# A change to a kernel

A Trainium2 kernel in raw Bass. Each change is traced through the code before it is run; then its result is given, and at the end why.

## The inputs

From the reference program:

~~~python
kernel_name = 'mk_rec_standalone_d1_rec_r8_06926e'
_drawn_inputs = setup_inputs
def setup_inputs(seed: int=0):
    np.random.seed(seed)
    _w = jnp.asarray
    def _rec_inputs():
        import jax
        import jax.numpy as jnp
        _rk = jax.random.key(seed)
        r_inputs = -0.000292821 + 1.00034 * jax.random.normal(jax.random.fold_in(_rk, 1), (1024, 32, 64), jnp.float32)
        return r_inputs
    r_inputs = _rec_inputs()
    def _L0_rec_setup():
        import jax, jax.numpy as jnp
        import numpy as np
        B, F_SIZE, DIM = (256, 32, 64)
        LAYER_SIZES = (128, 128)
        def _cin_forward(inputs, Ws, bs):
            batch, _, dim = inputs.shape
            x0 = inputs
            h = inputs
            finals = []
            n_layers = len(Ws)
            for i in range(n_layers):
                H = h.shape[1]
                M = x0.shape[1]
                z = jnp.einsum('bhd,bmd->bhmd', h, x0).reshape(batch, H * M, dim)
                out = jnp.einsum('bcd,oc->bod', z, Ws[i]) + bs[i][None, :, None]
                out = jax.nn.relu(out)
                size = Ws[i].shape[0]
                if i != n_layers - 1:
                    h = out[:, :size // 2, :]
                    finals.append(out[:, size // 2:, :])
                else:
                    finals.append(out)
            result = jnp.concatenate(finals, axis=1)
            return jnp.sum(result, axis=-1)
        key = jax.random.key(seed)
        k1, k2, k3 = jax.random.split(key, 3)
        inputs = jax.random.normal(k1, (B, F_SIZE, DIM), dtype=jnp.float32)
        W0 = jax.random.normal(k2, (128, F_SIZE * F_SIZE), dtype=jnp.float32) * 0.03
        b0 = jnp.zeros((128,), dtype=jnp.float32)
        W1 = jax.random.normal(k3, (128, 64 * F_SIZE), dtype=jnp.float32) * 0.03
        b1 = jnp.zeros((128,), dtype=jnp.float32)
        return {'inputs': inputs, 'W0': W0, 'b0': b0, 'W1': W1, 'b1': b1}
    _L0_rec_all = _L0_rec_setup()
    _L0_rec_in = {k: v for k, v in _L0_rec_all.items() if k in ('W0', 'b0', 'W1', 'b1')}
    del _L0_rec_all
    return {'r_inputs': r_inputs, 'L0_rec_W0': _L0_rec_in['W0'], 'L0_rec_b0': _L0_rec_in['b0'], 'L0_rec_W1': _L0_rec_in['W1'], 'L0_rec_b1': _L0_rec_in['b1']}
def setup_inputs(seed=0):
    import zlib
    import numpy as np
    out = dict(_drawn_inputs(seed))
    spreads = {'L0_rec_b0': (0.0, 0.1), 'L0_rec_b1': (0.0, 0.1)}
    factors = {}
    for name, (base, spread) in spreads.items():
        noise = np.random.default_rng([zlib.crc32(name.encode()), seed]).standard_normal(out[name].shape)
        drawn = base * np.exp(spread * noise) if base else spread * noise
        out[name] = jnp.asarray(drawn.astype(out[name].dtype))
    for name, factor in factors.items():
        out[name] = (out[name] * factor).astype(out[name].dtype)
    return out
~~~

## The kernel

This version passes the check below.

~~~python
from contextlib import ExitStack
import concourse.bass as bass
from concourse import mybir
F32 = mybir.dt.float32
F32R = mybir.dt.float32r
ALU = mybir.AluOpType
ACT = mybir.ActivationFunctionType
AX_X = mybir.AxisListType.X
P = 128
N = 512
DIM = 64
BPC = N // DIM
BODY = 4
RING = 4
GPC = 5
LOADS = 5
def past(count, n):
    return not isinstance(count, int) or count >= n
def build(nc, xT, w0, w0swap, w1, wuv, sel, b0, b1, outT):
    S = xT.shape[1]
    CHUNKS = S // N
    BATCH = S // DIM
    assert CHUNKS % BODY == 0 and (BODY * GPC) % RING == 0
    with ExitStack() as ctx:
        def sb(name, shape, dt=F32):
            return ctx.enter_context(nc.sbuf_tensor(name, shape, dt))
        def sem(name):
            return ctx.enter_context(nc.semaphore(name))
        q = sb("q", [P, BODY, 4, N])
        a = sb("a", [P, BODY, N])
        uv = sb("uv", [P, BODY, 2, N])
        z = sb("z", [P, RING, 4, N])
        zuv = sb("zuv", [P, 2, N])
        w0_sb = sb("w0_sb", [P, 4, P])
        w0s_sb = sb("w0s_sb", [P, 4, P])
        w1_sb = sb("w1_sb", [P, 16, P])
        wuv_sb = sb("wuv_sb", [P, P])
        sel_sb = sb("sel_sb", [P, 4, P])
        selr = sb("selr", [P, 4, P], F32R)
        b0_sb = sb("b0_sb", [P, 1])
        b1_sb = sb("b1_sb", [P, 1])
        r0 = sb("r0", [P, 2, N])
        hs = sb("hs", [P, 2, N], F32R)
        r1 = sb("r1", [P, 2, N])
        sum0 = sb("sum0", [P, BATCH])
        sum1 = sb("sum1", [P, BATCH])
        p_ps = ctx.enter_context(nc.psum_tensor("p_ps", [P, 4, N], F32))
        out0 = ctx.enter_context(nc.psum_tensor("out0", [P, 2, N], F32))
        out1 = ctx.enter_context(nc.psum_tensor("out1", [P, 2, N], F32))
        weights_loaded = sem("weights_loaded")
        x_loaded = [sem(f"x_loaded{s}") for s in range(BODY)]
        w_ready = sem("w_ready")
        sel_ready = sem("sel_ready")
        z_ready = sem("z_ready")
        zuv_ready = sem("zuv_ready")
        group_done = sem("group_done")
        layer0_done = sem("layer0_done")
        r0_ready = sem("r0_ready")
        hh_ready = sem("hh_ready")
        hl_ready = sem("hl_ready")
        p_ready = sem("p_ready")
        r1_ready = sem("r1_ready")
        sum0_ready = sem("sum0_ready")
        sum1_ready = sem("sum1_ready")
        stored = sem("stored")
        block = ctx.enter_context(nc.Block())
        def x_rows(pattern, row, c):
            return bass.AP(xT.tensor, row * S + c * N, [[st * S, n] for st, n in pattern] + [[1, N]])
        def run(eng, chunk):
            for c in range(BODY):
                chunk(c, c)
            with eng.Fori(BODY, CHUNKS - BODY, BODY) as base:
                for k in range(BODY):
                    chunk(base + k, k)
            for k in range(BODY):
                chunk(CHUNKS - BODY + k, k)
        def group1(c, j):
            return c * GPC + 2 + j - (isinstance(c, int) and c == CHUNKS - 1)
        def slot1(c, k, j):
            return (k * GPC + 2 + j - (isinstance(c, int) and c == CHUNKS - 1)) % RING
        def visit(c):
            return c // BODY + 1
        @block.sync
        def _(sp):
            def load(c, k):
                if past(c, BODY):
                    sp.wait_ge(z_ready, (c - BODY) * GPC + 6)
                sp.dma_start(q[:, k], x_rows([(0, 16), (4, 8), (1, 4)], 0, c)).then_inc(x_loaded[k], 16)
                sp.dma_start(a[0:96, k], x_rows([(4, 3), (1, 4), (4, 8)], 4, c)).then_inc(x_loaded[k], 16)
                sp.dma_start(a[96:128, k], x_rows([(1, 4), (4, 8)], 44, c)).then_inc(x_loaded[k], 16)
                sp.dma_start(uv[:, k, 0], x_rows([(0, 8), (1, 16)], 0, c)).then_inc(x_loaded[k], 16)
                sp.dma_start(uv[:, k, 1], x_rows([(0, 2), (1, 64)], 76, c)).then_inc(x_loaded[k], 16)
            run(sp, load)
            sp.wait_ge(sum0_ready, CHUNKS)
            sp.wait_ge(sum1_ready, CHUNKS)
            sp.dma_start(outT[0:64, :], sum0[64:128, :]).then_inc(stored, 16)
            sp.dma_start(outT[64:192, :], sum1[:, :]).then_inc(stored, 16)
            sp.wait_ge(stored, 32)
        @block.scalar
        def _(act):
            for dst, src in ((w0_sb, w0), (w0s_sb, w0swap), (w1_sb, w1), (wuv_sb, wuv), (sel_sb, sel), (b0_sb, b0), (b1_sb, b1)):
                act.dma_start(dst[:], src).then_inc(weights_loaded, 16)
            act.wait_ge(weights_loaded, 7 * 16)
            nc.scalar.activation(selr[:], sel_sb[:], ACT.Copy).then_inc(sel_ready, 1)
            def relu0(c, k):
                act.wait_ge(layer0_done, c + 1)
                if past(c, 2):
                    act.wait_ge(sum0_ready, c - 1)
                    act.wait_ge(hl_ready, c - 1)
                    act.wait_ge(p_ready, c - 1)
                nc.scalar.activation(r0[:, k % 2], out0[:, k % 2], ACT.Relu, bias=b0_sb[:]).then_inc(r0_ready, 1)
                nc.scalar.activation(hs[0:64, k % 2], out0[0:64, k % 2], ACT.Relu, bias=b0_sb[0:64]).then_inc(hh_ready, 1)
            def relu1(c, k):
                act.wait_ge(group_done, group1(c, 3) + 1)
                if past(c, 2):
                    act.wait_ge(sum1_ready, c - 1)
                nc.scalar.activation(r1[:, k % 2], out1[:, k % 2], ACT.Relu, bias=b1_sb[:]).then_inc(r1_ready, 1)
            relu0(0, 0)
            def chunk(c, k):
                if past(c, 1):
                    relu1(c - 1, (k - 1) % BODY)
                if not (isinstance(c, int) and c + 1 >= CHUNKS):
                    relu0(c + 1, (k + 1) % BODY)
            run(act, chunk)
            relu1(CHUNKS - 1, BODY - 1)
        @block.vector
        def _(dve):
            dve.wait_ge(weights_loaded, 7 * 16)
            nc.vector.tensor_tensor(w0_sb[:], w0_sb[:], w0s_sb[:], ALU.add).then_inc(w_ready, 1)
            def products0(c, k, g, slot):
                dve.wait_ge(x_loaded[k], 16 * LOADS * visit(c))
                if past(g, RING):
                    dve.wait_ge(group_done, g - RING + 1)
                nc.vector.tensor_tensor(z[:, slot], a[:, k].unsqueeze(1).to_broadcast([P, 4, N]), q[:, k], ALU.mult).then_inc(z_ready, 1)
                if past(c, 2):
                    dve.wait_ge(layer0_done, c - 1)
                nc.vector.tensor_tensor(zuv[:, k % 2], uv[:, k, 0], uv[:, k, 1], ALU.mult).then_inc(zuv_ready, 1)
            def products1(c, k, j, g, slot):
                if j == 0:
                    dve.wait_ge(p_ready, c + 1)
                if past(g, RING):
                    dve.wait_ge(group_done, g - RING + 1)
                nc.vector.tensor_tensor(z[:, slot], p_ps[:], q[:, k, j].unsqueeze(1).to_broadcast([P, 4, N]), ALU.mult).then_inc(z_ready, 1)
            def low_h(c, k):
                dve.wait_ge(r0_ready, c + 1)
                dve.wait_ge(hh_ready, c + 1)
                nc.vector.tensor_tensor(hs[64:128, k % 2], r0[0:64, k % 2], hs[0:64, k % 2].bitcast(F32), ALU.subtract).then_inc(hl_ready, 1)
            def sums0(c, k):
                nc.vector.tensor_reduce(sum0[64:128, bass.ds(c * BPC, BPC)], r0[64:128, k % 2].rearrange("p (b d) -> p b d", d=DIM), AX_X, ALU.add).then_inc(sum0_ready, 1)
            def sums1(c, k):
                dve.wait_ge(r1_ready, c + 1)
                nc.vector.tensor_reduce(sum1[:, bass.ds(c * BPC, BPC)], r1[:, k % 2].rearrange("p (b d) -> p b d", d=DIM), AX_X, ALU.add).then_inc(sum1_ready, 1)
            products0(0, 0, 0, 0)
            products0(1, 1, 1, 1)
            low_h(0, 0)
            sums0(0, 0)
            def chunk(c, k):
                for j in range(4):
                    products1(c, k, j, group1(c, j), slot1(c, k, j))
                    if j == 2 and not (isinstance(c, int) and c + 1 >= CHUNKS):
                        low_h(c + 1, (k + 1) % BODY)
                if not (isinstance(c, int) and c + 1 >= CHUNKS):
                    sums0(c + 1, (k + 1) % BODY)
                if past(c, 1):
                    sums1(c - 1, (k - 1) % BODY)
                if not (isinstance(c, int) and c + 2 >= CHUNKS):
                    products0(c + 2, (k + 2) % BODY, c * GPC + 6, (k * GPC + 6) % RING)
            run(dve, chunk)
            sums1(CHUNKS - 1, BODY - 1)
        @block.tensor
        def _(pe):
            pe.wait_ge(w_ready, 1)
            pe.wait_ge(sel_ready, 1)
            def contract0(c, k, g, slot):
                if past(c, 2):
                    pe.wait_ge(r0_ready, c - 1)
                    pe.wait_ge(hh_ready, c - 1)
                pe.wait_ge(z_ready, g + 1)
                for j in range(4):
                    last = nc.tensor.matmul(out0[:, k % 2], w0_sb[:, j], z[:, slot, j], start=j == 0, stop=False)
                last.then_inc(group_done, 1)
                pe.wait_ge(zuv_ready, c + 1)
                nc.tensor.matmul(out0[:, k % 2], wuv_sb[0:64], zuv[0:64, k % 2], start=False, stop=True).then_inc(layer0_done, 1)
            def contract1(c, k, j, g, slot):
                if j == 0 and past(c, 2):
                    pe.wait_ge(r1_ready, c - 1)
                pe.wait_ge(z_ready, g + 1)
                for i in range(4):
                    last = nc.tensor.matmul(out1[:, k % 2], w1_sb[:, 4 * j + i], z[:, slot, i], start=j + i == 0, stop=j + i == 6)
                last.then_inc(group_done, 1)
            def select(c, k):
                pe.wait_ge(hl_ready, c + 1)
                pe.wait_ge(hh_ready, c + 1)
                if past(c, 1):
                    pe.wait_ge(z_ready, c * GPC + 1)
                for i in range(4):
                    last = nc.tensor.matmul(p_ps[:, i], selr[:, i], hs[:, k % 2], start=True, stop=True)
                last.then_inc(p_ready, 1)
            contract0(0, 0, 0, 0)
            contract0(1, 1, 1, 1)
            select(0, 0)
            def chunk(c, k):
                for j in range(4):
                    contract1(c, k, j, group1(c, j), slot1(c, k, j))
                    if j == 1 and not (isinstance(c, int) and c + 1 >= CHUNKS):
                        select(c + 1, (k + 1) % BODY)
                if not (isinstance(c, int) and c + 2 >= CHUNKS):
                    contract0(c + 2, (k + 2) % BODY, c * GPC + 6, (k * GPC + 6) % RING)
            run(pe, chunk)
def kernel(r_inputs, L0_rec_W0, L0_rec_b0, L0_rec_W1, L0_rec_b1):
    import numpy as np
    import concourse.bacc as bacc
    from concourse.bass_utils import run_bass_kernel_spmd
    x = np.asarray(r_inputs)
    B, M, D = x.shape
    xT = np.ascontiguousarray(np.transpose(x, (1, 0, 2))).reshape(M, B * D)
    f = np.arange(16)
    xT = np.concatenate([xT, xT[0:12], xT[16:32], xT[16:32]] + [xT[4 * (f // 4) + e] for e in range(4)], axis=0)
    s, i, mb = (t.reshape(-1) for t in np.meshgrid(np.arange(4), np.arange(4), np.arange(8), indexing="ij"))
    block = np.where(s < 3, (mb + s + 1) % 8, 4 + mb % 4)
    fa = 4 * block + i
    w0t = np.ascontiguousarray(np.asarray(L0_rec_W0).T)
    w0t = np.concatenate([w0t, np.zeros((1, 128), w0t.dtype)], axis=0)
    fq = 4 * mb[:, None] + np.arange(4)[None, :]
    w0 = w0t[fa[:, None] * 32 + fq]
    w0swap = w0t[np.where((block != mb)[:, None], fq * 32 + fa[:, None], 1024)]
    wuv = np.concatenate([w0t[f * 32 + 4 * (f // 4) + e] for e in range(4)], axis=0)
    wuv = np.concatenate([wuv, wuv], axis=0)
    w1 = np.asarray(L0_rec_W1).reshape(128, 16, 4, 8, 4).transpose(1, 3, 4, 2, 0).reshape(128, 16, 128)
    sel = np.zeros((128, 4, 128), np.float32)
    r = np.arange(128)
    for ii in range(4):
        sel[4 * (r // 8) + ii, ii, r] = 1
        sel[64 + 4 * (r // 8) + ii, ii, r] = 1
    arrays = {"xT": xT, "w0": w0, "w0swap": w0swap, "w1": w1, "wuv": wuv, "sel": sel,
              "b0": np.asarray(L0_rec_b0).reshape(128, 1), "b1": np.asarray(L0_rec_b1).reshape(128, 1)}
    arrays = {n: np.ascontiguousarray(v) for n, v in arrays.items()}
    nc = bacc.Bacc("TRN2", target_bir_lowering=False, num_devices=1)
    args = [nc.dram_tensor(n, v.shape, mybir.dt.from_np(v.dtype), kind="ExternalInput").ap() for n, v in arrays.items()]
    outT = nc.dram_tensor("outT", (192, B), F32, kind="ExternalOutput").ap()
    build(nc, *args, outT)
    res = run_bass_kernel_spmd(nc, [arrays], core_ids=[0])
    return np.ascontiguousarray(res.results[0]["outT"].T)
~~~

## The check

Each version is built for the chip and then run in the instruction-level simulator with its race detector on. The run must end, and the outputs must be finite and agree with the reference within bounds. A version can fail by a data race, a semaphore race, a deadlock, NaN or inf, wrong values, a read of memory that it has not written, or a refusal by the build. The simulator fills memory that was never written with NaN and refuses most reads of bytes that still belong to an earlier tile.

## Change 1, to the kernel above

~~~diff
--- before.py
+++ after.py
@@ -13,10 +13,18 @@
 BODY = 4
 RING = 4
 GPC = 5
-LOADS = 5
+LOADS = 7
+BY_POOL = (3, 3, 2, 3, 2)
+BY_DVE = (0, 0, 0, 0, 2)
+SPLIT = tuple(p + d for p, d in zip(BY_POOL, BY_DVE))
+NATIVE1 = [4 * j + n for j in range(4) for n in range(SPLIT[j], 4)]
+PAIRS = 40
+COPY1, COPY2, COPY3 = [(0, 0, 40)], [(40, 0, 24), (104, 24, 16)], [(64, 0, 40)]
+UVP = 3 * PAIRS
+ROW_BLOCKS, ROW_OPPOSITE, ROW_PAIRS = 4, 44, 76
 def past(count, n):
     return not isinstance(count, int) or count >= n
-def build(nc, xT, w0, w0swap, w1, wuv, sel, b0, b1, outT):
+def build(nc, xT, w0, w0swap, w1, sel, takes, b0, b1, outT):
     S = xT.shape[1]
     CHUNKS = S // N
     BATCH = S // DIM
@@ -24,35 +32,57 @@
     with ExitStack() as ctx:
         def sb(name, shape, dt=F32):
             return ctx.enter_context(nc.sbuf_tensor(name, shape, dt))
+        def ps(name, shape):
+            return ctx.enter_context(nc.psum_tensor(name, shape, F32))
         def sem(name):
             return ctx.enter_context(nc.semaphore(name))
         q = sb("q", [P, BODY, 4, N])
-        a = sb("a", [P, BODY, N])
-        uv = sb("uv", [P, BODY, 2, N])
+        auv = sb("auv", [P, 2, 3, N])
         z = sb("z", [P, RING, 4, N])
-        zuv = sb("zuv", [P, 2, N])
-        w0_sb = sb("w0_sb", [P, 4, P])
-        w0s_sb = sb("w0s_sb", [P, 4, P])
-        w1_sb = sb("w1_sb", [P, 16, P])
-        wuv_sb = sb("wuv_sb", [P, P])
-        sel_sb = sb("sel_sb", [P, 4, P])
+        zh = sb("zh", [P, RING, 4, N], F32R)
+        zl = sb("zl", [P, RING, 4, N], F32R)
+        zuv = sb("zuv", [P, N], F32R)
+        staged_w1 = z[:, RING - 2].rearrange("p s n -> p (s n)").rearrange("p (s o) -> p s o", o=P)
+        staged = z[:, RING - 1].rearrange("p s n -> p (s n)").rearrange("p (s o) -> p s o", o=P)
+        staged_w0, staged_w0swap, staged_sel = staged[:, 0:5], staged[:, 5:10], staged[:, 10:14]
+        w0f = sb("w0f", [P, 5, P])
+        w0h = sb("w0h", [P, 5, P], F32R)
+        w0l = sb("w0l", [P, 5, P], F32R)
+        wuv_low = sb("wuv_low", [P, P])
+        wuv = sb("wuv", [P, P], F32R)
+        w1f = sb("w1f", [P, max(1, len(NATIVE1)), P])
+        w1h = sb("w1h", [P, 16, P], F32R)
+        w1l = sb("w1l", [P, 16, P], F32R)
         selr = sb("selr", [P, 4, P], F32R)
+        takes_sb = sb("takes_sb", [P, 2])
         b0_sb = sb("b0_sb", [P, 1])
         b1_sb = sb("b1_sb", [P, 1])
-        r0 = sb("r0", [P, 2, N])
         hs = sb("hs", [P, 2, N], F32R)
-        r1 = sb("r1", [P, 2, N])
+        r1 = sb("r1", [P, N])
         sum0 = sb("sum0", [P, BATCH])
         sum1 = sb("sum1", [P, BATCH])
-        p_ps = ctx.enter_context(nc.psum_tensor("p_ps", [P, 4, N], F32))
-        out0 = ctx.enter_context(nc.psum_tensor("out0", [P, 2, N], F32))
-        out1 = ctx.enter_context(nc.psum_tensor("out1", [P, 2, N], F32))
-        weights_loaded = sem("weights_loaded")
+        p_ps = ps("p_ps", [P, 4, N])
+        au_ps = ps("au_ps", [P, 2, N])
+        out0 = ps("out0", [P, N])
+        out1 = ps("out1", [P, N])
+        w0_loaded = sem("w0_loaded")
+        w1_loaded = sem("w1_loaded")
+        pad_ready = sem("pad_ready")
         x_loaded = [sem(f"x_loaded{s}") for s in range(BODY)]
-        w_ready = sem("w_ready")
-        sel_ready = sem("sel_ready")
+        w0f_ready = sem("w0f_ready")
+        w0h_ready = sem("w0h_ready")
+        w0l_ready = sem("w0l_ready")
+        selr_ready = sem("selr_ready")
+        w1h_ready = sem("w1h_ready")
+        w1l_ready = sem("w1l_ready")
+        au_ready = sem("au_ready")
         z_ready = sem("z_ready")
-        zuv_ready = sem("zuv_ready")
+        zh_ready = sem("zh_ready")
+        zl_pool_ready = sem("zl_pool_ready")
+        zl_dve_ready = sem("zl_dve_ready")
+        uv_ready = sem("uv_ready")
+        uvh_ready = sem("uvh_ready")
+        uvl_ready = sem("uvl_ready")
         group_done = sem("group_done")
         layer0_done = sem("layer0_done")
         r0_ready = sem("r0_ready")
@@ -64,32 +94,49 @@
         sum1_ready = sem("sum1_ready")
         stored = sem("stored")
         block = ctx.enter_context(nc.Block())
-        def x_rows(pattern, row, c):
-            return bass.AP(xT.tensor, row * S + c * N, [[st * S, n] for st, n in pattern] + [[1, N]])
+        def is_last(c, n=1):
+            return isinstance(c, int) and c >= CHUNKS - n
+        def group1(c, j):
+            return c * GPC + 2 + j - is_last(c)
+        def slot1(c, k, j):
+            return (k * GPC + 2 + j - is_last(c)) % RING
+        def group0(c):
+            return c if isinstance(c, int) and c < 2 else (c - 2) * GPC + 6
+        def slot0(c, k):
+            return c % RING if isinstance(c, int) and c < 2 else ((k - 2) % BODY * GPC + 6) % RING
+        def among1(c, j, slabs):
+            has = [n > 0 for n in slabs]
+            return 2 * has[4] + c * sum(has) + sum(has[:j + 1]) - (has[4] and is_last(c))
+        def among0(c, slabs):
+            has = [n > 0 for n in slabs]
+            return (c + 1) * has[4] if isinstance(c, int) and c < 2 else 2 * has[4] + (c - 1) * sum(has)
         def run(eng, chunk):
-            for c in range(BODY):
-                chunk(c, c)
+            for k in range(BODY):
+                chunk(k, k)
             with eng.Fori(BODY, CHUNKS - BODY, BODY) as base:
                 for k in range(BODY):
                     chunk(base + k, k)
             for k in range(BODY):
                 chunk(CHUNKS - BODY + k, k)
-        def group1(c, j):
-            return c * GPC + 2 + j - (isinstance(c, int) and c == CHUNKS - 1)
-        def slot1(c, k, j):
-            return (k * GPC + 2 + j - (isinstance(c, int) and c == CHUNKS - 1)) % RING
-        def visit(c):
-            return c // BODY + 1
+        def next_(k, n=1):
+            return (k + n) % BODY
+        def x_rows(pattern, row, c):
+            return bass.AP(xT.tensor, row * S + c * N, [[step * S, n] for step, n in pattern] + [[1, N]])
         @block.sync
         def _(sp):
             def load(c, k):
                 if past(c, BODY):
                     sp.wait_ge(z_ready, (c - BODY) * GPC + 6)
                 sp.dma_start(q[:, k], x_rows([(0, 16), (4, 8), (1, 4)], 0, c)).then_inc(x_loaded[k], 16)
-                sp.dma_start(a[0:96, k], x_rows([(4, 3), (1, 4), (4, 8)], 4, c)).then_inc(x_loaded[k], 16)
-                sp.dma_start(a[96:128, k], x_rows([(1, 4), (4, 8)], 44, c)).then_inc(x_loaded[k], 16)
-                sp.dma_start(uv[:, k, 0], x_rows([(0, 8), (1, 16)], 0, c)).then_inc(x_loaded[k], 16)
-                sp.dma_start(uv[:, k, 1], x_rows([(0, 2), (1, 64)], 76, c)).then_inc(x_loaded[k], 16)
+                if past(c, 2):
+                    sp.wait_ge(au_ready, c - 1)
+                    sp.wait_ge(uv_ready, c - 1)
+                sp.dma_start(auv[0:96, k % 2, 0], x_rows([(4, 3), (1, 4), (4, 8)], ROW_BLOCKS, c)).then_inc(x_loaded[k], 16)
+                sp.dma_start(auv[96:128, k % 2, 0], x_rows([(1, 4), (4, 8)], ROW_OPPOSITE, c)).then_inc(x_loaded[k], 16)
+                for first, pair, n in COPY1 + COPY2 + COPY3:
+                    sp.dma_start(auv[first:first + n, k % 2, 1:3],
+                                 x_rows([(1, n), (PAIRS, 2)], ROW_PAIRS + pair, c)).then_inc(x_loaded[k], 16)
+            sp.wait_ge(pad_ready, 1)
             run(sp, load)
             sp.wait_ge(sum0_ready, CHUNKS)
             sp.wait_ge(sum1_ready, CHUNKS)
@@ -98,114 +145,220 @@
             sp.wait_ge(stored, 32)
         @block.scalar
         def _(act):
-            for dst, src in ((w0_sb, w0), (w0s_sb, w0swap), (w1_sb, w1), (wuv_sb, wuv), (sel_sb, sel), (b0_sb, b0), (b1_sb, b1)):
-                act.dma_start(dst[:], src).then_inc(weights_loaded, 16)
-            act.wait_ge(weights_loaded, 7 * 16)
-            nc.scalar.activation(selr[:], sel_sb[:], ACT.Copy).then_inc(sel_ready, 1)
-            def relu0(c, k):
+            for dst, src in ((staged_w0, w0), (staged_w0swap, w0swap), (takes_sb[:], takes), (b0_sb[:], b0)):
+                act.dma_start(dst, src).then_inc(w0_loaded, 16)
+            for dst, src in [(staged_sel, sel), (staged_w1, w1), (b1_sb[:], b1)] + [(w1f[:, n], w1[:, slab]) for n, slab in enumerate(NATIVE1)]:
+                act.dma_start(dst, src).then_inc(w1_loaded, 16)
+            def fetch(c, k):
+                act.wait_ge(x_loaded[k], 16 * LOADS * (c // BODY + 1))
+                if past(c, 1):
+                    act.wait_ge(z_ready, group0(c - 1) + 1)
+                    act.wait_ge(uvl_ready, c)
+                nc.scalar.activation(au_ps[:], auv[:, k % 2, 0:2], ACT.Copy).then_inc(au_ready, 1)
+            def high(j, group, slot):
+                if SPLIT[j]:
+                    act.wait_ge(z_ready, group + 1)
+                    nc.scalar.activation(zh[:, slot, 0:SPLIT[j]], z[:, slot, 0:SPLIT[j]], ACT.Copy).then_inc(zh_ready, 1)
+            def high_uv(c):
+                act.wait_ge(uv_ready, c + 1)
+                if past(c, 1):
+                    act.wait_ge(layer0_done, c)
+                nc.scalar.activation(zuv[0:UVP], au_ps[0:UVP, 1], ACT.Copy).then_inc(uvh_ready, 1)
+            def relu_h(c, k):
                 act.wait_ge(layer0_done, c + 1)
+                nc.scalar.activation(out0[0:64], out0[0:64], ACT.Relu, bias=b0_sb[0:64]).then_inc(r0_ready, 1)
                 if past(c, 2):
-                    act.wait_ge(sum0_ready, c - 1)
-                    act.wait_ge(hl_ready, c - 1)
                     act.wait_ge(p_ready, c - 1)
-                nc.scalar.activation(r0[:, k % 2], out0[:, k % 2], ACT.Relu, bias=b0_sb[:]).then_inc(r0_ready, 1)
-                nc.scalar.activation(hs[0:64, k % 2], out0[0:64, k % 2], ACT.Relu, bias=b0_sb[0:64]).then_inc(hh_ready, 1)
-            def relu1(c, k):
+                act.wait_ge(r0_ready, c + 1)
+                nc.scalar.activation(hs[0:64, k % 2], out0[0:64], ACT.Copy).then_inc(hh_ready, 1)
+            def sums0(c):
+                for b in range(BPC):
+                    row = out0[64:128, b * DIM:(b + 1) * DIM]
+                    last = nc.scalar.activation(row, row, ACT.Relu, bias=b0_sb[64:128],
+                                                accum_out=sum0[64:128, bass.ds(c * BPC + b, 1)])
+                last.then_inc(sum0_ready, 1)
+            def relu1(c):
                 act.wait_ge(group_done, group1(c, 3) + 1)
-                if past(c, 2):
-                    act.wait_ge(sum1_ready, c - 1)
-                nc.scalar.activation(r1[:, k % 2], out1[:, k % 2], ACT.Relu, bias=b1_sb[:]).then_inc(r1_ready, 1)
-            relu0(0, 0)
+                if past(c, 1):
+                    act.wait_ge(sum1_ready, c)
+                nc.scalar.activation(r1[:], out1[:], ACT.Relu, bias=b1_sb[:]).then_inc(r1_ready, 1)
+            fetch(0, 0)
+            act.wait_ge(w0f_ready, 1)
+            nc.scalar.activation(w0h[:], w0f[:], ACT.Copy).then_inc(w0h_ready, 1)
+            high(4, group0(0), slot0(0, 0))
+            high_uv(0)
+            act.wait_ge(w1_loaded, (3 + len(NATIVE1)) * 16)
+            nc.scalar.activation(selr[:], staged_sel, ACT.Copy).then_inc(selr_ready, 1)
+            nc.scalar.activation(w1h[:], staged_w1, ACT.Copy).then_inc(w1h_ready, 1)
+            fetch(1, 1)
+            high(4, group0(1), slot0(1, 1))
+            relu_h(0, 0)
+            sums0(0)
+            high_uv(1)
             def chunk(c, k):
-                if past(c, 1):
-                    relu1(c - 1, (k - 1) % BODY)
-                if not (isinstance(c, int) and c + 1 >= CHUNKS):
-                    relu0(c + 1, (k + 1) % BODY)
+                high(0, group1(c, 0), slot1(c, k, 0))
+                if past(c, 1):
+                    relu1(c - 1)
+                high(1, group1(c, 1), slot1(c, k, 1))
+                if not is_last(c):
+                    relu_h(c + 1, next_(k))
+                high(2, group1(c, 2), slot1(c, k, 2))
+                if not is_last(c, 2):
+                    fetch(c + 2, next_(k, 2))
+                if not is_last(c):
+                    sums0(c + 1)
+                high(3, group1(c, 3), slot1(c, k, 3))
+                if not is_last(c, 2):
+                    high(4, group0(c + 2), slot0(c + 2, next_(k, 2)))
+                    high_uv(c + 2)
             run(act, chunk)
-            relu1(CHUNKS - 1, BODY - 1)
+            relu1(CHUNKS - 1)
+        @block.gpsimd
+        def _(pool):
+            def low(j, highs, slot):
+                if BY_POOL[j]:
+                    pool.wait_ge(zh_ready, highs)
+                    nc.gpsimd.tensor_tensor(zl[:, slot, 0:BY_POOL[j]], z[:, slot, 0:BY_POOL[j]],
+                                            zh[:, slot, 0:BY_POOL[j]].bitcast(F32), ALU.subtract).then_inc(zl_pool_ready, 1)
+            nc.gpsimd.memset(auv[96:128, :, 1], 0.0).then_inc(pad_ready, 1)
+            low(4, among0(0, SPLIT), slot0(0, 0))
+            low(4, among0(1, SPLIT), slot0(1, 1))
+            def chunk(c, k):
+                for j in range(4):
+                    low(j, among1(c, j, SPLIT), slot1(c, k, j))
+                if not is_last(c, 2):
+                    low(4, among0(c + 2, SPLIT), slot0(c + 2, next_(k, 2)))
+            run(pool, chunk)
         @block.vector
         def _(dve):
-            dve.wait_ge(weights_loaded, 7 * 16)
-            nc.vector.tensor_tensor(w0_sb[:], w0_sb[:], w0s_sb[:], ALU.add).then_inc(w_ready, 1)
-            def products0(c, k, g, slot):
-                dve.wait_ge(x_loaded[k], 16 * LOADS * visit(c))
-                if past(g, RING):
-                    dve.wait_ge(group_done, g - RING + 1)
-                nc.vector.tensor_tensor(z[:, slot], a[:, k].unsqueeze(1).to_broadcast([P, 4, N]), q[:, k], ALU.mult).then_inc(z_ready, 1)
+            def products0(c, k):
+                slot = slot0(c, k)
+                dve.wait_ge(x_loaded[k], 16 * LOADS * (c // BODY + 1))
+                dve.wait_ge(au_ready, c + 1)
                 if past(c, 2):
-                    dve.wait_ge(layer0_done, c - 1)
-                nc.vector.tensor_tensor(zuv[:, k % 2], uv[:, k, 0], uv[:, k, 1], ALU.mult).then_inc(zuv_ready, 1)
-            def products1(c, k, j, g, slot):
+                    dve.wait_ge(group_done, group0(c) - RING + 1)
+                nc.vector.tensor_tensor(z[:, slot], au_ps[:, 0].unsqueeze(1).to_broadcast([P, 4, N]), q[:, k], ALU.mult).then_inc(z_ready, 1)
+            def products_uv(k):
+                nc.vector.tensor_tensor(au_ps[0:UVP, 1], au_ps[0:UVP, 1], auv[0:UVP, k % 2, 2], ALU.mult).then_inc(uv_ready, 1)
+            def products1(c, k, j):
+                slot = slot1(c, k, j)
                 if j == 0:
                     dve.wait_ge(p_ready, c + 1)
-                if past(g, RING):
-                    dve.wait_ge(group_done, g - RING + 1)
+                if past(group1(c, j), RING):
+                    dve.wait_ge(group_done, group1(c, j) - RING + 1)
                 nc.vector.tensor_tensor(z[:, slot], p_ps[:], q[:, k, j].unsqueeze(1).to_broadcast([P, 4, N]), ALU.mult).then_inc(z_ready, 1)
+            def low(j, highs, slot):
+                if BY_DVE[j]:
+                    dve.wait_ge(zh_ready, highs)
+                    some = slice(BY_POOL[j], SPLIT[j])
+                    nc.vector.tensor_tensor(zl[:, slot, some], z[:, slot, some], zh[:, slot, some].bitcast(F32), ALU.subtract).then_inc(zl_dve_ready, 1)
+            def low_uv(c):
+                dve.wait_ge(uvh_ready, c + 1)
+                nc.vector.tensor_tensor(zuv[64:64 + PAIRS], au_ps[64:64 + PAIRS, 1], zuv[64:64 + PAIRS].bitcast(F32), ALU.subtract).then_inc(uvl_ready, 1)
             def low_h(c, k):
-                dve.wait_ge(r0_ready, c + 1)
                 dve.wait_ge(hh_ready, c + 1)
-                nc.vector.tensor_tensor(hs[64:128, k % 2], r0[0:64, k % 2], hs[0:64, k % 2].bitcast(F32), ALU.subtract).then_inc(hl_ready, 1)
-            def sums0(c, k):
-                nc.vector.tensor_reduce(sum0[64:128, bass.ds(c * BPC, BPC)], r0[64:128, k % 2].rearrange("p (b d) -> p b d", d=DIM), AX_X, ALU.add).then_inc(sum0_ready, 1)
-            def sums1(c, k):
+                nc.vector.tensor_tensor(hs[64:128, k % 2], out0[0:64], hs[0:64, k % 2].bitcast(F32), ALU.subtract).then_inc(hl_ready, 1)
+            def sums1(c):
                 dve.wait_ge(r1_ready, c + 1)
-                nc.vector.tensor_reduce(sum1[:, bass.ds(c * BPC, BPC)], r1[:, k % 2].rearrange("p (b d) -> p b d", d=DIM), AX_X, ALU.add).then_inc(sum1_ready, 1)
-            products0(0, 0, 0, 0)
-            products0(1, 1, 1, 1)
+                nc.vector.tensor_reduce(sum1[:, bass.ds(c * BPC, BPC)], r1[:].rearrange("p (b d) -> p b d", d=DIM), AX_X, ALU.add).then_inc(sum1_ready, 1)
+            dve.wait_ge(w0_loaded, 4 * 16)
+            nc.vector.tensor_tensor(w0f[:], staged_w0, staged_w0swap, ALU.add).then_inc(w0f_ready, 1)
+            products0(0, 0)
+            products_uv(0)
+            dve.wait_ge(w0h_ready, 1)
+            nc.vector.tensor_tensor(w0l[:], w0f[:], w0h[:].bitcast(F32), ALU.subtract).then_inc(w0l_ready, 1)
+            dve.wait_ge(w0l_ready, 1)
+            nc.vector.tensor_scalar(wuv_low[:], w0l[:, 4].bitcast(F32), takes_sb[:, 1:2], None, ALU.mult).then_inc(w0l_ready, 1)
+            dve.wait_ge(w0l_ready, 2)
+            nc.vector.scalar_tensor_tensor(wuv[:], w0h[:, 4].bitcast(F32), takes_sb[:, 0:1], wuv_low[:], ALU.mult, ALU.add).then_inc(w0l_ready, 1)
+            low(4, among0(0, SPLIT), slot0(0, 0))
+            low_uv(0)
+            products0(1, 1)
+            products_uv(1)
+            dve.wait_ge(w1h_ready, 1)
+            nc.vector.tensor_tensor(w1l[:], staged_w1, w1h[:].bitcast(F32), ALU.subtract).then_inc(w1l_ready, 1)
             low_h(0, 0)
-            sums0(0, 0)
+            dve.wait_ge(w1l_ready, 1)
+            dve.wait_ge(selr_ready, 1)
             def chunk(c, k):
-                for j in range(4):
-                    products1(c, k, j, group1(c, j), slot1(c, k, j))
-                    if j == 2 and not (isinstance(c, int) and c + 1 >= CHUNKS):
-                        low_h(c + 1, (k + 1) % BODY)
-                if not (isinstance(c, int) and c + 1 >= CHUNKS):
-                    sums0(c + 1, (k + 1) % BODY)
-                if past(c, 1):
-                    sums1(c - 1, (k - 1) % BODY)
-                if not (isinstance(c, int) and c + 2 >= CHUNKS):
-                    products0(c + 2, (k + 2) % BODY, c * GPC + 6, (k * GPC + 6) % RING)
+                products1(c, k, 0)
+                if not is_last(c):
+                    low(4, among0(c + 1, SPLIT), slot0(c + 1, next_(k)))
+                    low_uv(c + 1)
+                products1(c, k, 1)
+                low(0, among1(c, 0, SPLIT), slot1(c, k, 0))
+                products1(c, k, 2)
+                low(1, among1(c, 1, SPLIT), slot1(c, k, 1))
+                products1(c, k, 3)
+                low(2, among1(c, 2, SPLIT), slot1(c, k, 2))
+                if not is_last(c):
+                    low_h(c + 1, next_(k))
+                if past(c, 1):
+                    sums1(c - 1)
+                if not is_last(c, 2):
+                    products0(c + 2, next_(k, 2))
+                    products_uv(k)
+                low(3, among1(c, 3, SPLIT), slot1(c, k, 3))
             run(dve, chunk)
-            sums1(CHUNKS - 1, BODY - 1)
+            sums1(CHUNKS - 1)
         @block.tensor
         def _(pe):
-            pe.wait_ge(w_ready, 1)
-            pe.wait_ge(sel_ready, 1)
-            def contract0(c, k, g, slot):
-                if past(c, 2):
-                    pe.wait_ge(r0_ready, c - 1)
-                    pe.wait_ge(hh_ready, c - 1)
-                pe.wait_ge(z_ready, g + 1)
-                for j in range(4):
-                    last = nc.tensor.matmul(out0[:, k % 2], w0_sb[:, j], z[:, slot, j], start=j == 0, stop=False)
+            def contract(out, slot, j, among, opens, closes, wf, wh, wl):
+                if SPLIT[j]:
+                    pe.wait_ge(zh_ready, among(SPLIT))
+                for n in range(SPLIT[j]):
+                    nc.tensor.matmul(out, wh(n), zh[:, slot, n], start=opens and n == 0, stop=False)
+                    last = nc.tensor.matmul(out, wl(n), zh[:, slot, n], start=False, stop=False)
+                for n in range(SPLIT[j], 4):
+                    last = nc.tensor.matmul(out, wf(n), z[:, slot, n], start=opens and n == 0, stop=closes and n == 3 and not SPLIT[j])
+                if BY_DVE[j]:
+                    pe.wait_ge(zl_dve_ready, among(BY_DVE))
+                if BY_POOL[j]:
+                    pe.wait_ge(zl_pool_ready, among(BY_POOL))
+                for n in range(SPLIT[j]):
+                    last = nc.tensor.matmul(out, wh(n), zl[:, slot, n], start=False, stop=closes and n == SPLIT[j] - 1)
                 last.then_inc(group_done, 1)
-                pe.wait_ge(zuv_ready, c + 1)
-                nc.tensor.matmul(out0[:, k % 2], wuv_sb[0:64], zuv[0:64, k % 2], start=False, stop=True).then_inc(layer0_done, 1)
-            def contract1(c, k, j, g, slot):
-                if j == 0 and past(c, 2):
-                    pe.wait_ge(r1_ready, c - 1)
-                pe.wait_ge(z_ready, g + 1)
-                for i in range(4):
-                    last = nc.tensor.matmul(out1[:, k % 2], w1_sb[:, 4 * j + i], z[:, slot, i], start=j + i == 0, stop=j + i == 6)
-                last.then_inc(group_done, 1)
+            def contract0(c, k):
+                if past(c, 1):
+                    pe.wait_ge(hl_ready, c)
+                    pe.wait_ge(sum0_ready, c)
+                pe.wait_ge(z_ready, group0(c) + 1)
+                contract(out0[:], slot0(c, k), 4, lambda slabs: among0(c, slabs), True, False,
+                         lambda n: w0f[:, n], lambda n: w0h[:, n], lambda n: w0l[:, n])
+                pe.wait_ge(uvh_ready, c + 1)
+                pe.wait_ge(uvl_ready, c + 1)
+                nc.tensor.matmul(out0[:], wuv[0:UVP], zuv[0:UVP], start=False, stop=True).then_inc(layer0_done, 1)
+            def contract1(c, k, j):
+                if j == 0 and past(c, 1):
+                    pe.wait_ge(r1_ready, c)
+                pe.wait_ge(z_ready, group1(c, j) + 1)
+                contract(out1[:], slot1(c, k, j), j, lambda slabs: among1(c, j, slabs), j == 0, j == 3,
+                         lambda n: w1f[:, NATIVE1.index(4 * j + n)], lambda n: w1h[:, 4 * j + n], lambda n: w1l[:, 4 * j + n])
             def select(c, k):
                 pe.wait_ge(hl_ready, c + 1)
-                pe.wait_ge(hh_ready, c + 1)
-                if past(c, 1):
-                    pe.wait_ge(z_ready, c * GPC + 1)
+                if past(c, 1):
+                    pe.wait_ge(z_ready, group1(c - 1, 3) + 1)
                 for i in range(4):
                     last = nc.tensor.matmul(p_ps[:, i], selr[:, i], hs[:, k % 2], start=True, stop=True)
                 last.then_inc(p_ready, 1)
-            contract0(0, 0, 0, 0)
-            contract0(1, 1, 1, 1)
+            pe.wait_ge(w0h_ready, 1)
+            pe.wait_ge(w0l_ready, 3)
+            contract0(0, 0)
+            pe.wait_ge(selr_ready, 1)
             select(0, 0)
+            contract0(1, 1)
+            pe.wait_ge(w1_loaded, (3 + len(NATIVE1)) * 16)
+            pe.wait_ge(w1h_ready, 1)
+            pe.wait_ge(w1l_ready, 1)
             def chunk(c, k):
-                for j in range(4):
-                    contract1(c, k, j, group1(c, j), slot1(c, k, j))
-                    if j == 1 and not (isinstance(c, int) and c + 1 >= CHUNKS):
-                        select(c + 1, (k + 1) % BODY)
-                if not (isinstance(c, int) and c + 2 >= CHUNKS):
-                    contract0(c + 2, (k + 2) % BODY, c * GPC + 6, (k * GPC + 6) % RING)
+                contract1(c, k, 0)
+                contract1(c, k, 1)
+                if not is_last(c):
+                    select(c + 1, next_(k))
+                contract1(c, k, 2)
+                contract1(c, k, 3)
+                if not is_last(c, 2):
+                    contract0(c + 2, next_(k, 2))
             run(pe, chunk)
 def kernel(r_inputs, L0_rec_W0, L0_rec_b0, L0_rec_W1, L0_rec_b1):
     import numpy as np
@@ -213,30 +366,36 @@
     from concourse.bass_utils import run_bass_kernel_spmd
     x = np.asarray(r_inputs)
     B, M, D = x.shape
-    xT = np.ascontiguousarray(np.transpose(x, (1, 0, 2))).reshape(M, B * D)
-    f = np.arange(16)
-    xT = np.concatenate([xT, xT[0:12], xT[16:32], xT[16:32]] + [xT[4 * (f // 4) + e] for e in range(4)], axis=0)
+    fields = np.ascontiguousarray(np.transpose(x, (1, 0, 2))).reshape(M, B * D)
+    pairs = np.array([(4 * k + i, 4 * k + j) for k in range(4) for i in range(4) for j in range(i, 4)])
+    xT = np.concatenate([fields, fields[0:12], fields[16:32], fields[16:32], fields[pairs[:, 0]], fields[pairs[:, 1]]], axis=0)
     s, i, mb = (t.reshape(-1) for t in np.meshgrid(np.arange(4), np.arange(4), np.arange(8), indexing="ij"))
     block = np.where(s < 3, (mb + s + 1) % 8, 4 + mb % 4)
-    fa = 4 * block + i
-    w0t = np.ascontiguousarray(np.asarray(L0_rec_W0).T)
-    w0t = np.concatenate([w0t, np.zeros((1, 128), w0t.dtype)], axis=0)
+    fa = (4 * block + i)[:, None]
     fq = 4 * mb[:, None] + np.arange(4)[None, :]
-    w0 = w0t[fa[:, None] * 32 + fq]
-    w0swap = w0t[np.where((block != mb)[:, None], fq * 32 + fa[:, None], 1024)]
-    wuv = np.concatenate([w0t[f * 32 + 4 * (f // 4) + e] for e in range(4)], axis=0)
-    wuv = np.concatenate([wuv, wuv], axis=0)
+    w0t = np.concatenate([np.asarray(L0_rec_W0).T, np.zeros((1, 128), np.float32)], axis=0)
+    rows = np.full((P, 5), 1024)
+    swapped = np.full((P, 5), 1024)
+    rows[:, 0:4] = fa * 32 + fq
+    swapped[:, 0:4] = np.where(block[:, None] != mb[:, None], fq * 32 + fa, 1024)
+    takes = np.zeros((P, 2), np.float32)
+    for part, copy in ((0, COPY1), (1, COPY2), (0, COPY3)):
+        for first, pair, n in copy:
+            u, v = pairs[pair:pair + n, 0], pairs[pair:pair + n, 1]
+            rows[first:first + n, 4] = u * 32 + v
+            swapped[first:first + n, 4] = np.where(u != v, v * 32 + u, 1024)
+            takes[first:first + n, part] = 1
     w1 = np.asarray(L0_rec_W1).reshape(128, 16, 4, 8, 4).transpose(1, 3, 4, 2, 0).reshape(128, 16, 128)
-    sel = np.zeros((128, 4, 128), np.float32)
-    r = np.arange(128)
-    for ii in range(4):
-        sel[4 * (r // 8) + ii, ii, r] = 1
-        sel[64 + 4 * (r // 8) + ii, ii, r] = 1
-    arrays = {"xT": xT, "w0": w0, "w0swap": w0swap, "w1": w1, "wuv": wuv, "sel": sel,
+    sel = np.zeros((P, 4, P), np.float32)
+    r = np.arange(P)
+    for n in range(4):
+        sel[4 * (r // 8) + n, n, r] = 1
+        sel[64 + 4 * (r // 8) + n, n, r] = 1
+    arrays = {"xT": xT, "w0": w0t[rows], "w0swap": w0t[swapped], "w1": w1, "sel": sel, "takes": takes,
               "b0": np.asarray(L0_rec_b0).reshape(128, 1), "b1": np.asarray(L0_rec_b1).reshape(128, 1)}
-    arrays = {n: np.ascontiguousarray(v) for n, v in arrays.items()}
+    arrays = {name: np.ascontiguousarray(a) for name, a in arrays.items()}
     nc = bacc.Bacc("TRN2", target_bir_lowering=False, num_devices=1)
-    args = [nc.dram_tensor(n, v.shape, mybir.dt.from_np(v.dtype), kind="ExternalInput").ap() for n, v in arrays.items()]
+    args = [nc.dram_tensor(name, a.shape, mybir.dt.from_np(a.dtype), kind="ExternalInput").ap() for name, a in arrays.items()]
     outT = nc.dram_tensor("outT", (192, B), F32, kind="ExternalOutput").ap()
     build(nc, *args, outT)
     res = run_bass_kernel_spmd(nc, [arrays], core_ids=[0])
~~~

### Trace

1. The hunks in order.
- Constants: `LOADS = 7`, `SPLIT = (3,3,2,3,4)`, `NATIVE1 = [3,7,10,11,15]`, `UVP = 120`; COPY1 to COPY3 give four row ranges.
- Buffers: `auv` (2 slots) replaces `a` and `uv`; new `zh`, `zl`, `w0h/l`, `w1h/l`, `wuv`, `zuv` in F32R; weights are staged in `z` slots 2 and 3. PSUM: `p_ps` 4 banks, `au_ps` 2, `out0` 1, `out1` 1. Many new semaphores.
- Helpers: `group0`, `slot0`, `among0`, `among1`.
- Sync: seven loads per chunk, new waits on `au_ready`, `uv_ready`, `pad_ready`.
- Scalar: `fetch` copies `auv` into `au_ps`; `high`, `high_uv`, `relu_h` in place in `out0`, `sums0` with `accum_out`.
- New gpsimd block: a memset and `low`.
- Vector: products from `au_ps`, `products_uv` in place in `au_ps[:, 1]`, `low`, `low_uv`, `low_h` from `out0`.
- Tensor: split matmuls in `contract`, one `wuv` matmul.
- Host: pair rows, `takes`, 5-slab `w0`.

2. Space. SBUF per partition in KiB: `q` 32, `auv` 12, `z`, `zh`, `zl` 96, `zuv` 2, `w0f/h/l` 7.5, `wuv_low` and `wuv` 1, `w1f` 2.5, `w1h/l` 16, `selr` 2, `hs` 4, `r1` 2, the sums 8. That is about 185, more than 20 under the roughly 208 usable. PSUM takes 4+2+1+1 = 8 banks, exactly all.

3. Load counts and written bytes. Per chunk: `q`, two `auv[..., 0]` loads, four COPY loads, 7 in all, matching `16 * LOADS`. The COPY ranges cover partitions 0-39, 40-63, 104-119 and 64-103, so 0-119. `fetch` reads `auv[:, k % 2, 0:2]` on all 128 partitions; 120-127 of column 1 come from `memset(auv[96:128, :, 1], 0.0)`, which `sp.wait_ge(pad_ready, 1)` puts before every load. Column 2 is read only on `0:UVP`. Do the counts on `x_loaded[k]` mix visits? Load c waits `z_ready >= (c-4)*5+6`, which follows the products of chunk c-4. `auv` slot reuse waits `au_ready >= c-1` and `uv_ready >= c-1`, the two readers of chunk c-2.

4. Staging in `z`. Groups 0 and 1 use slots 0 and 1. Slot 2 is first written by `products1(0,0,0)`, slot 3 by `products1(0,0,1)`. Both stand behind `dve.wait_ge(w1l_ready, 1)` and `dve.wait_ge(selr_ready, 1)`; `w1l` followed `w1h_ready`, and `w0f` completed before `w0h_ready`. Every reader of the staged weights has finished.

5. Counters. Vector produces groups 0, 1, then per chunk 5c+2..5c+5 and 5c+6. With CHUNKS = 128, chunk 126 omits group 636, and chunk 127 uses `group1 = 636..639`. All five `SPLIT` are non-zero, so `zh_ready` counts one per group: `among0(0)=1`, `among0(1)=2`, `among1(0,0)=3`, `among0(2)=7`, `among1(127,0)=2+635+1-1=637`, each group+1. `BY_POOL` counts the same. `BY_DVE` counts only layer-0 groups: `among0(0)=1`, `among0(2)=3`, `among0(c)=c+1`. The counts agree with the increments.

6. Ring reuse. `products1` waits `group_done >= g-3`. The last matmul of `contract` follows the waits on `zl_dve_ready` and `zl_pool_ready`, so the readers of `z`, `zh` and `zl` in that slot are done. `high` waits `z_ready`, Pool waits `zh_ready`, and both inherit that order.

7. Deadlock? Prologue: fetch(0), products0(0), high(4), both lows, high_uv(0), low_uv(0), contract0(0). Then fetch(1) waits `z_ready>=1` and `uvl_ready>=1`, both met. relu_h(0), sums0(0), low_h(0), select(0). contract0(1) needs `zl_dve_ready>=2` and `uvl_ready>=2`, which Vector gives in chunk 0 after `products1(0,0,0)`, needing only `p_ready>=1`. select(c+1) waits `hl_ready>=c+2`; low_h(c+1) follows products1(c,3), which waits `group_done>=5c+2`, from contract0(c+1), earlier on the tensor queue. relu_h(c+1) stands before high(2) on Scalar and needs only `layer0_done>=c+2`. No cycle appears.

8. Banks of `au_ps`. fetch(c) writes both banks after `z_ready>=group0(c-1)+1` and `uvl_ready>=c`. low_uv(c-1) followed `uvh_ready`, so high_uv has finished reading too. `products_uv` has no wait of its own, but sits behind the `au_ready` wait in `products0`. high_uv waits `uv_ready`, low_uv waits `uvh_ready`. Scalar and Vector take bank 1 in turn. `zuv` is rewritten after `layer0_done>=c`.

9. `out0`, now one bank shared by Scalar and Vector. After `hh_ready` reaches 1, Vector's `low_h(0,0)` reads `out0[0:64]`. Scalar goes straight on to `sums0(0)`, reading and writing `out0[64:128, b*64:(b+1)*64]`. Nothing orders the two: `sums0` carries no wait, `low_h` waits only `hh_ready`. In the loop the same pair recurs for c+1. Is this a bank conflict? The Trainium skill, "PSUM — Partial Sum Buffer", states that the collision is per bank and 32-partition quadrant, and that two engines on different quadrants of one bank ran clean when measured. Vector is in quadrants 0-1, Scalar in 2-3, so the hardware rule is kept. The same page gives guarding by whole bank as the simple version; whether the simulator's detector is that coarse, the Trainium skill does not say. The old kernel never overlapped Scalar and Vector in a bank of `out0`, since Vector's `low_h` and `sums0` both read `r0` in SBUF.

10. Rest of `out0` and `out1`. `sums0(c)` has no `layer0_done` wait but follows relu_h(c) on the Scalar queue, which waited for it. The in-place Relu and the `hs` copy are separated by `act.wait_ge(r0_ready, c + 1)`. contract0(c) overwrites after `hl_ready>=c` and `sum0_ready>=c`. The eight `sums0` rows are disjoint. `out1` is reopened after `r1_ready>=c`; `r1` is rewritten after `sum1_ready>=c`. `hs[64:128]` is written after `hh_ready`, which followed `p_ready>=c-1`.

11. Operands. Each Vector instruction has at most one PSUM tensor input. `low_uv` spans partitions 64-103, starting at a quadrant edge. GpSimd touches SBUF only. Engine writes into F32R SBUF tiles are not DMA casts; `w1f` is loaded F32 to F32. The matmul on `wuv[0:UVP]` has 120 rows from partition 0. `accum_out` takes a loop-register offset `bass.ds(c * BPC + b, 1)`, and GpSimd writes F32R; on whether the builder accepts either, the Trainium skill does not say. Groups open with `start` on the first `wh(0)` matmul and close once.

12. Values. `wuv` is `w0h*takes0 + w0l*takes1`: rows 0-39 give wh·zh, rows 40-63 and 104-119 give wl·zh, rows 64-103 give wh·zl, with `low_uv` rewriting exactly 64-103. The dropped wl·zl term is second order. The pair DMA reads u at row 76+pair and v at row 116+pair, matching `fields[pairs[:,0]]` after 32+12+16+16 = 76 rows. The 40 pairs with `swapped` for u≠v cover the 64 ordered pairs of blocks 0-3 that the old `wuv` covered. The three `w0l_ready` waits order the Vector read-after-write chain, and PE waits for 3.

13. Weighing. No certain fault was found in counts, ring slots, written bytes or values. The riskiest new access is `low_h` reading `out0[0:64]` while `sums0` works in `out0[64:128]`; it is closed only by the partition slices, which put the two engines in different quadrants, not by a semaphore. A bank-wide detector would flag it in the prologue, and a builder refusal of the new operand forms ranks second. The forecast is a pass, with a race report as the main alternative.

Verdict before the run: it passes the check (chance of passing: 57 in 100).

### Result

The version passed the check.

## Why change 1 passed

A near version read memory that it had not written, or went out of bounds:

~~~text
RuntimeError: Attempt to read data for sbuf tensor auv (id: 7) accessed memory that's partially uninitialized
~~~

From that version to this one:

~~~diff
--- before.py
+++ after.py
@@ -68,4 +68,5 @@
         w0_loaded = sem("w0_loaded")
         w1_loaded = sem("w1_loaded")
+        pad_ready = sem("pad_ready")
         x_loaded = [sem(f"x_loaded{s}") for s in range(BODY)]
         w0f_ready = sem("w0f_ready")
@@ -136,4 +137,5 @@
                     sp.dma_start(auv[first:first + n, k % 2, 1:3],
                                  x_rows([(1, n), (PAIRS, 2)], ROW_PAIRS + pair, c)).then_inc(x_loaded[k], 16)
+            sp.wait_ge(pad_ready, 1)
             run(sp, load)
             sp.wait_ge(sum0_ready, CHUNKS)
@@ -219,4 +221,5 @@
                     nc.gpsimd.tensor_tensor(zl[:, slot, 0:BY_POOL[j]], z[:, slot, 0:BY_POOL[j]],
                                             zh[:, slot, 0:BY_POOL[j]].bitcast(F32), ALU.subtract).then_inc(zl_pool_ready, 1)
+            nc.gpsimd.memset(auv[96:128, :, 1], 0.0).then_inc(pad_ready, 1)
             low(4, among0(0, SPLIT), slot0(0, 0))
             low(4, among0(1, SPLIT), slot0(1, 1))
~~~

The weak spot is `fetch`: `nc.scalar.activation(au_ps[:], auv[:, k % 2, 0:2], ACT.Copy)` reads columns 0 and 1 of `auv` on all 128 partitions. Column 0 is loaded in full (`auv[0:96, ...]`, `auv[96:128, ...]`). Column 1 is loaded only by COPY1 to COPY3, on partitions 0-39, 40-63, 104-119 and 64-103, so no DMA writes 120-127.

`nc.gpsimd.memset(auv[96:128, :, 1], 0.0)` fills them in both slots. The near version lacked it and stopped on "sbuf tensor auv ... partially uninitialized". The message names no instruction; the reader is likely `fetch(0, 0)`, since `products_uv` reads `auv` only on `0:UVP`, all loaded.

The deciding rule comes from the message: every byte that a Copy activation like the one in `fetch` reads must have been written, even if unused later. Nothing reads `au_ps[:, 1]` above partition 119, so on a chip the gap would likely not reach the output (not run).

The memset also covers 96-119, which the loads write. `sp.wait_ge(pad_ready, 1)` puts it before every load, and through `x_loaded` before `fetch`. Without that wait the zeros could land on loaded pairs (not run).

The trace in hindsight. Step 3 decided it: it found partitions 120-127 and closed them with the memset and `pad_ready`. Step 13 ranked `out0` as riskier.

Step 7, "needs only `layer0_done>=c+2`": `relu_h(c+1)` also waits `r0_ready>=c+2` and, from c = 1, `p_ready>=c`. Step 12, "three `w0l_ready` waits order the Vector ... chain": Vector has two waits (1, 2) and three increments.

Steps 9 and 11 left doubts open. The result settles them for the checker: no race was reported for `low_h` beside `sums0` in different quadrants of `out0`, and the build took the register-offset `accum_out` and GpSimd's F32R write. For the chip, the quadrant case rests on the Trainium skill's "PSUM — Partial Sum Buffer".

To carry over. When a change merges buffers and one instruction reads the merged tile on all 128 partitions, list the partitions each load writes per column and find a writer for the remainder. If a memset pads the gap and overlaps loaded partitions, check that the loads wait for it.
